# A change to a kernel

A Trainium2 kernel in raw Bass. Each change is traced through the code before it is run; then its result is given, and at the end why.

## The kernel

This version passes the check below. Parts that the changes do not touch are left out, as marked.

~~~python
import concourse.bass as bass
from concourse import mybir
from contextlib import ExitStack
def decoder_layer(nc, x, x_t, ctx, w_qkvo, x_w, x_bias, bv_row, router_t, gu_t, down_t, consts, route_consts, out):
    fp32 = mybir.dt.float32
    fp32r = mybir.dt.float32r
    i32 = mybir.dt.int32
    u32 = mybir.dt.uint32
    ALU = mybir.AluOpType
    ACT = mybir.ActivationFunctionType
    AX = mybir.AxisListType
    B, P, C = x.shape
    KC = C // P
    HEADS = 16
    DH1 = C // HEADS
    DH2 = P // HEADS
    EPS = 1e-5
    Z_EPS = 1e-6
    PAIRS = B // 2
    es = ExitStack()
    with es:
        def sb(name, shape, dt=fp32, stack=es):
            return stack.enter_context(nc.sbuf_tensor(name, shape, dt))
        def ps(name, shape, stack):
            return stack.enter_context(nc.psum_tensor(name, shape, fp32))
        def sem(name):
            return es.enter_context(nc.semaphore(name))
        def wait(eng, s, n):
            if isinstance(n, int) and n <= 0:
                return
            eng.wait_ge(s, n)
        def upto(n, most):
            return min(n, most) if isinstance(n, int) else n
        def over_pairs(eng, body, lag):
            head = (lag + 1) // 2
            for t in range(head):
                for u in range(2):
                    body(t, u)
            with eng.Fori(head, PAIRS) as t:
                for u in range(2):
                    body(t, u)
            for t in range(PAIRS, PAIRS + head):
                for u in range(2):
                    body(t, u)
# ... lines 45 to 50 left out
        ident = cst[:, 0:P]
# ... lines 52 to 60 left out
        zeros = sb("zeros", [P, C])
        zeros_set = sem("zeros_set")
        grouped_zeroed = sem("grouped_zeroed")
        most_blocks = (2 * B * P + gu_t.shape[0] * (P - 1)) // P
        grouped = nc.dram_tensor("grouped", [most_blocks * P, C], fp32)
        expert_rows = nc.dram_tensor("expert_rows", [most_blocks * P, C], fp32)
        with ExitStack() as s1:
            w1 = sb("w1", [P, 4, KC, C], fp32, s1)
            xt_b = sb("xt_b", [P, 2, KC, P], fp32, s1)
# ... lines 70 to 107 left out
            with nc.Block() as block:
                @block.sync
                def _(sp):
                    sp.dma_start(w1[:, 0:3], w_qkvo[:, 0:3]).then_inc(w1_in, 16)
                    sp.dma_start(cst[:], consts).then_inc(consts_in, 16)
                    def load(t, u):
                        wait(sp, v_done, 2 * t + u - 1)
                        sp.dma_start(xt_b[:, u], x_t[:, :, bass.ds((2 * t + u) * P, P)]).then_inc(x_in[u], 16)
                        sp.dma_start(x1[:, bass.ds(2 * t + u, 1), :],
                                     x[bass.ds(2 * t + u, 1), :, :].rearrange("b p c -> p b c")).then_inc(x_in[u], 16)
                    load(0, 0)
                    load(0, 1)
                    sp.dma_start(w1[:, 3], w_qkvo[:, 3]).then_inc(w1_in, 16)
                    with sp.Fori(1, PAIRS) as t:
                        load(t, 0)
                        load(t, 1)
# ... lines 124 to 168 left out
                    def step(t, u):
                        for part, lag in ((project, 0), (keys_values, 1), (output, 2), (numerators, 1)):
                            at = stage(t, u, lag)
                            if at:
                                part(*at)
                    over_pairs(pe, step, 3)
                @block.scalar
                def _(act):
                    def exponent(i, u):
                        n = 2 * i + u
                        act.wait_ge(neg_done, n + 1)
                        act.activation(qk_neg[:, u], qk_neg[:, u], ACT.Exp).then_inc(exp_done, 1)
                    def hold_v(i, u):
                        n = 2 * i + u
                        act.wait_ge(v_done, n + 1)
                        act.wait_ge(ones_set, 1)
                        wait(act, kv_done, n - 1)
                        act.copy(v_one[:, u, :, 0:P], p_v[u][:, :].rearrange("p (m c) -> p m c", m=KC)).then_inc(v_held, 1)
                    def step(t, u):
                        for part, lag in ((exponent, 0), (hold_v, 0)):
                            at = stage(t, u, lag)
                            if at:
                                part(*at)
                    over_pairs(act, step, 3)
                @block.gpsimd
                def _(pool):
                    pool.memset(neg_half[:], -0.5).then_inc(neg_half_set, 1)
                    pool.memset(zeros[:], 0.0).then_inc(zeros_set, 1)
                    pool.wait_ge(zeros_set, 1)
                    pool.dma_start(grouped.ap().rearrange("(n p) c -> p n c", p=P),
                                   zeros[:, :].rearrange("p (o c) -> p o c", o=1).broadcast_to([P, most_blocks, C])
                                   ).then_inc(grouped_zeroed, 16)
                    pool.wait_ge(neg_half_set, 1)
                    def deviation(i, u):
                        n = 2 * i + u
                        pool.wait_ge(ln1_chain, 3 * n + 3)
                        pool.tensor_tensor(rstd1[:, u], ve1[:, u], neg_half[:], ALU.pow).then_inc(rstd_done, 1)
                    def step(t, u):
                        at = stage(t, u, 2)
                        if at:
                            deviation(*at)
                    over_pairs(pool, step, 3)
# ... lines 211 to 261 left out
                    def step(t, u):
                        for part, lag in ((negative_part, 0), (block_diagonal, 1), (feature, 0), (normalise, 3),
                                          (statistics, 2), (divide, 1)):
                            at = stage(t, u, lag)
                            if at:
                                part(*at)
                    over_pairs(dve, step, 3)
                    dve.wait_ge(x1_done, B)
        J = 4
        G = HEADS // J
        ROWS = J * 3 * DH2
        SHIFT = P - ROWS
        T = C
        TC = T // P
        TILES = 2 * G
        SCALE = 1.0 / DH2 ** 0.5
        PART_WRITES = 16 * 5
        STACK_LOADS = 16 * (1 + 3 * J)
        with ExitStack() as s2:
# ... lines 281 to 300 left out
            parts = [nc.dram_tensor(f"parts{u}", [2, 3, J * DH2, G, T], fp32) for u in range(2)]
# ... lines 302 to 344 left out
            with nc.Block() as block:
# ... lines 346 to 375 left out
                    def step(t, u):
                        for part, lag in ((load_ctx, 0), (stack, 1), (write_parts, 0)):
                            at = stage(t, u, lag)
                            if at:
                                part(*at)
# ... lines 381 to 464 left out
                    def step(t, u):
                        new, next_v, old = stage(t, u, 0), stage(t, u, 1), stage(t, u, 3)
                        for g in range(G):
                            rough, final, pv = schedule(t, u, g)
                            for k in range(4 * TC // 2):
                                if rough:
                                    rough_scores(*rough, k)
                                if k % 2 == 0 and final:
                                    scores(*final, k // 2)
                                if k % 2 == 1 and pv:
                                    weighted(*pv, k // 2)
                                if k == 1:
                                    before = stage(t, u, 2) if g else stage(t, u, 3)
                                    if before:
                                        maxima_rows(*before, (g - 1) % G)
                            if g == 1 and new:
                                queries_keys(*new)
                            if g == 2 and next_v:
                                values(*next_v)
                            if g == 3 and old:
                                gather(*old)
                            if g == 0:
                                behind = stage(t, u, 4)
                                if behind:
                                    output2(*behind)
# ... lines 490 to 515 left out
                    def step(t, u):
                        new, old = stage(t, u, 0), stage(t, u, 3)
                        for g in range(G):
                            rough, final, pv = schedule(t, u, g)
                            if final:
                                exponent2(*final, 0)
                            before = stage(t, u, 2) if g else stage(t, u, 3)
                            if before:
                                shift(*before, (g - 1) % G)
                            if final:
                                exponent2(*final, 1)
                            if g == 1 and new:
                                high(*new, 0)
                                high(*new, 1)
                            if g == 2 and old:
                                hold_o(*old)
                    over_pairs(act, step, 4)
                @block.gpsimd
                def _(pool):
                    pool.memset(v_pad[:, :, :, :, :, :].rearrange("p u c a j k -> p (u c a j k)"), 0.0).then_inc(v_preset, 1)
                    pool.memset(m_neg[:, :, :, :].rearrange("p u c k -> p (u c k)").bitcast(fp32), 0.0).then_inc(m_preset, 1)
                    pool.wait_ge(v_preset, 1)
                    for a in range(2):
                        ones = v_pad[:, :, :, :, :, :].rearrange("p u c a j k -> p (u c) a j k")
                        pool.memset(ones[:, :, a, :, 16 * a + DH2:16 * a + 2 * DH2], 1.0).then_inc(v_preset, 1)
                    def deviation2(i, u):
                        n = 2 * i + u
                        pool.wait_ge(ln2_chain, 3 * n + 3)
                        pool.tensor_tensor(rstd2[:, u], ve2[:, u], neg_half[:], ALU.pow).then_inc(rstd2_done, 1)
                    def step(t, u):
                        at = stage(t, u, 4)
                        if at:
                            deviation2(*at)
                    over_pairs(pool, step, 4)
# ... lines 550 to 614 left out
                    def normalise2(i, u):
                        n = 2 * i + u
                        dve.wait_ge(rstd2_done, n + 1)
                        dve.tensor_scalar(x2[:, bass.ds(n, 1), :].rearrange("p b c -> p (b c)"), res2[:, u],
                                          mv2[:, u, 0:1], rstd2[:, u], ALU.subtract, ALU.mult).then_inc(x2_done, 1)
                    def step(t, u):
                        new, next_v, old, behind = stage(t, u, 0), stage(t, u, 1), stage(t, u, 3), stage(t, u, 4)
                        for g in range(G):
                            rough, final, pv = schedule(t, u, g)
                            for k in range(4 * TC // 2):
                                if rough:
                                    maximum(*rough, k)
                            if rough:
                                split_maxima(*rough)
                            if g == 1 and new:
                                low(*new, 0)
                                low(*new, 1)
                            if g == 2 and next_v:
                                hold_v2(*next_v)
                            if g == 3 and old:
                                divide2(*old)
                            if g == 0 and behind:
                                statistics2(*behind)
                            if g == 1 and behind:
                                normalise2(*behind)
                    over_pairs(dve, step, 4)
                    dve.wait_ge(x2_done, B)
        E = gu_t.shape[0]
        F = gu_t.shape[4]
        HALF = F // 2
        FCH = 6
        CW = -(-HALF // 3)
        CHUNKS = [(h * HALF + c * CW, min(CW, HALF - c * CW)) for h in range(2) for c in range(3)]
        BLOCKS = (2 * B * P + E * (P - 1)) // P
        BE = B * E
        with ExitStack() as s3:
            gu = sb("gu", [P, E, KC, 2, F], fp32, s3)
            down = sb("down", [CW, E, FCH, C], fp32, s3)
            rt = sb("rt", [P, KC, E], fp32, s3)
            rc = sb("rc", [P, route_consts.shape[1]], fp32, s3)
            at = 0
            tables = []
            for width in (P, P, BE, E, BE, B * E, E * E, E * E, BLOCKS * E):
                tables.append(rc[:, at:at + width])
                at += width
            earlier_row, ones_pp, earlier_tile, same_expert, expert_no, steps_of_p, before_e, upto_e, block_no = tables
            slot_u = sb("slot_u", [P, 2, B], u32, s3)
            gate = sb("gate", [P, 2, B], fp32, s3)
            block_expert = sb("block_expert", [P, BLOCKS], i32, s3)
            rt_in = sem("rt_in")
            expert_load = sem("expert_load")
            expert_in = sem("expert_in")
            routed = sem("routed")
            with ExitStack() as s3r:
                x2t = sb("x2t", [P, 2, KC, P], fp32, s3r)
# ... lines 670 to 683 left out
                bounds = sb("bounds", [P, 2, E], fp32, s3r)
                pos = sb("pos", [P, B, E], fp32, s3r)
                pos_of = sb("pos_of", [P, 2, B, E], fp32, s3r)
                slot_f = sb("slot_f", [P, 2, B], fp32, s3r)
                behind = sb("behind", [P, BLOCKS, E], fp32, s3r)
                expert_f = sb("expert_f", [P, BLOCKS], fp32, s3r)
                p_t = [ps(f"p_t{i}", [P, KC, P], s3r) for i in range(2)]
                p_l = [ps(f"p_l{i}", [P, E], s3r) for i in range(2)]
                p_pos = ps("p_pos", [P, BE], s3r)
# ... lines 693 to 707 left out
                with nc.Block() as block:
                    @block.sync
                    def _(sp):
                        sp.dma_start(rt[:], router_t).then_inc(rt_in, 16)
                        sp.dma_start(rc[:], route_consts).then_inc(rt_in, 16)
                        for e in range(E):
                            sp.dma_start(gu[:, e], gu_t[e]).then_inc(expert_load, 16)
                            for c, (f, w) in enumerate(CHUNKS):
                                sp.dma_start(down[0:w, e, c], down_t[e, f:f + w, :]).then_inc(expert_load, 16)
                            sp.wait_ge(expert_load, 16 * (1 + FCH) * (e + 1))
                            sp.sem_inc(expert_in, 1)
                    @block.tensor
                    def _(pe):
                        def turn(i, u):
                            n = 2 * i + u
                            wait(pe, x2t_held, n - 1)
                            for c in range(KC):
                                last = pe.transpose(p_t[u][:, c], x2[:, n, c * P:(c + 1) * P], ident)
                            last.then_inc(t2_done, 1)
                        def logits(i, u):
                            n = 2 * i + u
                            pe.wait_ge(x2t_held, n + 1)
                            wait(pe, lg_held, n - 1)
                            for c in range(KC):
                                last = pe.matmul(p_l[u][:, :], x2t[:, u, c], rt[:, c], start=(c == 0), stop=(c == KC - 1))
                            last.then_inc(lg_done, 1)
                        pe.wait_ge(rt_in, 32)
                        for n in range(B + 1):
                            if n < B:
                                turn(n // 2, n % 2)
                            if n:
                                logits((n - 1) // 2, (n - 1) % 2)
                        pe.wait_ge(both_done, 1)
                        both_f = both[:, :, :].rearrange("p b e -> p (b e)")
                        pe.matmul(p_n[:, :], both_f, ones_pp, start=True, stop=True).then_inc(counted, 1)
                        pe.matmul(p_pos[:, :], earlier_row, both_f, start=True, stop=False)
                        pe.wait_ge(tile_n_held, 1)
                        pe.matmul(p_pos[:, :], tile_n[:, :], earlier_tile, start=False, stop=True)
                        pe.matmul(p_tot[:, :], tile_n[:, :], same_expert, start=True, stop=True).then_inc(pos_done, 1)
                    @block.scalar
                    def _(act):
                        for n in range(B):
                            act.wait_ge(t2_done, n + 1)
                            wait(act, lg_done, n - 1)
                            act.copy(x2t[:, n % 2], p_t[n % 2][:, :, :]).then_inc(x2t_held, 1)
                        act.wait_ge(gap_done, 1)
                        act.activation(gap_e[:, :], gap[:, :], ACT.Exp).then_inc(gap_exp, 1)
                        act.wait_ge(counted, 1)
                        act.copy(tile_n[:, :], p_n[:, :]).then_inc(tile_n_held, 1)
                    @block.vector
                    def _(dve):
                        chain = [0]
                        def then(ins):
                            chain[0] += 1
                            ins.then_inc(route_chain, 1)
                            dve.wait_ge(route_chain, chain[0])
# ... lines 764 to 797 left out
                            then(dve.tensor_tensor(pos_of[:, k], pick[:, k], pos[:], ALU.mult))
                            then(dve.tensor_reduce(slot_f[:, k], pos_of[:, k], AX.X, ALU.add))
                        then(dve.tensor_copy(slot_u[:], slot_f[:]))
                        then(dve.tensor_tensor(behind[:], block_no.rearrange("p (n e) -> p n e", e=E),
                                               bounds[:, 1:2, :].broadcast_to([P, BLOCKS, E]), ALU.is_ge))
                        then(dve.tensor_reduce(expert_f[:, :], behind[:], AX.X, ALU.add))
                        then(dve.tensor_scalar(block_expert[:, :], expert_f[:, :], float(E - 1), None, ALU.min))
            with ExitStack() as s3f:
                xg_b = sb("xg_b", [P, 2, C], fp32, s3f)
                xg_t = sb("xg_t", [P, 2, KC, P], fp32, s3f)
                silu_g = sb("silu_g", [P, 2, HALF], fp32, s3f)
                hid = sb("hid", [P, 2, F], fp32, s3f)
                hid_t = sb("hid_t", [CW, FCH, P], fp32, s3f)
                y_b = sb("y_b", [P, 2, C], fp32, s3f)
                p_g = [ps(f"p_g{h}", [P, HALF], s3f) for h in range(2)]
                p_u = [ps(f"p_u{h}", [P, HALF], s3f) for h in range(2)]
                p_ht = [ps(f"p_ht{h}", [CW, 3, P], s3f) for h in range(2)]
                p_out = ps("p_out", [P, C], s3f)
                p_xt = ps("p_xt", [P, KC, P], s3f)
                scattered = sem("scattered")
                xg_in = [sem("xg_in0"), sem("xg_in1")]
                xt3_done = sem("xt3_done")
                xt3_held = sem("xt3_held")
                gu_done = sem("gu_done")
                silu_done = sem("silu_done")
                hid_done = sem("hid_done")
                ht_done = sem("ht_done")
                ht_held = sem("ht_held")
                out_done = sem("out_done")
                y_held = sem("y_held")
                y_out = [sem("y_out0"), sem("y_out1")]
                LAST = BLOCKS - 1
                def over_blocks(eng, body):
                    for n in range(4):
                        body(n // 2, n % 2)
                    with eng.Fori(2, (BLOCKS + 1) // 2 - 1) as i:
                        body(i, 0)
                        body(i, 1)
                    for n in range(2 * ((BLOCKS + 1) // 2 - 1), BLOCKS + 1):
                        body(n // 2, n % 2)
                def is_block(i, u):
                    return not isinstance(i, int) or 2 * i + u < BLOCKS
                def prior(i, u):
                    return (i, 0) if u else (i - 1, 1)
                with nc.Block() as block:
                    @block.gpsimd
                    def _(pool):
                        pool.wait_ge(grouped_zeroed, 16)
                        for b in range(B):
                            for k in range(2):
                                pool.indirect_dma_start(grouped.ap(), bass.IndirectOffsetOnAxis(slot_u[:, k, b:b + 1], 0),
                                                        x2[:, b], None).then_inc(scattered, 16)
                    @block.sync
                    def _(sp):
                        def load(i, u):
                            n = 2 * i + u
                            wait(sp, xt3_done, n - 1)
                            sp.dma_start(xg_b[:, u], grouped.ap()[bass.ds(n * P, P), :]).then_inc(xg_in[u], 16)
                        sp.wait_ge(scattered, 16 * 2 * B)
                        load(0, 0)
                        def step(i, u):
                            n = 2 * i + u
                            if not isinstance(i, int) or n < LAST:
                                load(*((i, 1) if u == 0 else (i + 1, 0)))
                            if not isinstance(i, int) or n >= 1:
                                pi, pu = prior(i, u)
                                m = 2 * pi + pu
                                sp.wait_ge(y_held, m + 1)
                                sp.dma_start(expert_rows.ap()[bass.ds(m * P, P), :], y_b[:, pu]).then_inc(y_out[pu], 16)
                        over_blocks(sp, step)
                        for u in range(2):
                            sp.wait_ge(y_out[u], 16 * ((BLOCKS + 1 - u) // 2))
                    @block.tensor
                    def _(pe):
                        def turn(i, u):
                            n = 2 * i + u
                            pe.wait_ge(xg_in[u], 16 * i + 16)
                            wait(pe, xt3_held, n)
                            for c in range(KC):
                                last = pe.transpose(p_xt[:, c], xg_b[:, u, c * P:(c + 1) * P], ident)
                            last.then_inc(xt3_done, 1)
                        def gate_up(i, u, h, e):
                            n = 2 * i + u
                            if h == 0:
                                pe.wait_ge(xt3_held, n + 1)
                                pe.wait_ge(expert_in, e + 1)
                            wait(pe, hid_done, 2 * n + h - 1)
                            for k, p in enumerate((p_g[h], p_u[h])):
                                for c in range(KC):
                                    last = pe.matmul(p[:, :], xg_t[:, u, c], gu[:, bass.ds(e, 1), c, k, h * HALF:(h + 1) * HALF]
                                                     .rearrange("p e f -> p (e f)"),
                                                     start=(c == 0), stop=(c == KC - 1))
                            last.then_inc(gu_done, 1)
                        def turn_hidden(i, u):
                            n = 2 * i + u
                            for h in range(2):
                                pe.wait_ge(hid_done, 2 * n + h + 1)
                                wait(pe, ht_held, 2 * n + h - 1)
                                for c in range(3):
                                    f, w = CHUNKS[3 * h + c]
                                    last = pe.transpose(p_ht[h][0:w, c], hid[:, u, f:f + w], ident)
                                last.then_inc(ht_done, 1)
                        def down_product(i, u, e):
                            n = 2 * i + u
                            pe.wait_ge(ht_held, 2 * n + 2)
                            wait(pe, y_held, n)
                            for c, (f, w) in enumerate(CHUNKS):
                                last = pe.matmul(p_out[:, :], hid_t[0:w, c], down[0:w, bass.ds(e, 1), c, :]
                                                 .rearrange("p e f -> p (e f)"),
                                                 start=(c == 0), stop=(c == FCH - 1))
                            last.then_inc(out_done, 1)
                        def expert_of(i, u):
                            return pe.value_load(block_expert[0:1, bass.ds(2 * i + u, 1)], min_val=0, max_val=E - 1)
                        def step(i, u):
                            here = is_block(i, u)
                            before = not isinstance(i, int) or 2 * i + u >= 1
                            if here:
                                e = expert_of(i, u)
                                turn(i, u)
                                gate_up(i, u, 0, e)
                            if before:
                                turn_hidden(*prior(i, u))
                            if here:
                                gate_up(i, u, 1, e)
                            if before:
                                down_product(*prior(i, u), expert_of(*prior(i, u)))
                        over_blocks(pe, step)
                    @block.scalar
                    def _(act):
                        def hold_turned(i, u):
                            n = 2 * i + u
                            act.wait_ge(xt3_done, n + 1)
                            wait(act, gu_done, 2 * (n - 1))
                            act.copy(xg_t[:, u], p_xt[:, :, :]).then_inc(xt3_held, 1)
                        def silu(i, u, h):
                            n = 2 * i + u
                            act.wait_ge(gu_done, 2 * n + h + 1)
                            wait(act, hid_done, 2 * n + h - 1)
                            act.activation(silu_g[:, h], p_g[h][:, :], ACT.Silu).then_inc(silu_done, 1)
                        def hold_hidden(i, u, h):
                            n = 2 * i + u
                            act.wait_ge(ht_done, 2 * n + h + 1)
                            if h == 0:
                                wait(act, out_done, n)
                            act.copy(hid_t[:, 3 * h:3 * h + 2], p_ht[h][:, 0:2])
                            act.copy(hid_t[0:CHUNKS[2][1], 3 * h + 2], p_ht[h][0:CHUNKS[2][1], 2]).then_inc(ht_held, 1)
                        def step(i, u):
                            here = is_block(i, u)
                            before = not isinstance(i, int) or 2 * i + u >= 1
                            if here:
                                hold_turned(i, u)
                                silu(i, u, 0)
                            if before:
                                hold_hidden(*prior(i, u), 0)
                                hold_hidden(*prior(i, u), 1)
                            if here:
                                silu(i, u, 1)
                        over_blocks(act, step)
                    @block.vector
                    def _(dve):
                        def hidden(i, u, h):
                            n = 2 * i + u
                            dve.wait_ge(silu_done, 2 * n + h + 1)
                            wait(dve, ht_done, 2 * (n - 1))
                            dve.tensor_tensor(hid[:, u, h * HALF:(h + 1) * HALF], silu_g[:, h], p_u[h][:, :],
                                              ALU.mult).then_inc(hid_done, 1)
                        def hold_y(i, u):
                            n = 2 * i + u
                            dve.wait_ge(out_done, n + 1)
                            wait(dve, y_out[u], 16 * i)
                            dve.tensor_copy(y_b[:, u], p_out[:, :]).then_inc(y_held, 1)
                        def step(i, u):
                            here = is_block(i, u)
                            before = not isinstance(i, int) or 2 * i + u >= 1
                            if here:
                                hidden(i, u, 0)
                                hidden(i, u, 1)
                            if before:
                                hold_y(*prior(i, u))
                        over_blocks(dve, step)
            with ExitStack() as s3c:
                y_rows = sb("y_rows", [P, 4, 2, C], fp32, s3c)
                mix = sb("mix", [P, 2, C], fp32, s3c)
# ... lines 981 to 996 left out
                    def _(pool):
                        def fetch(b):
                            for k in range(2):
                                pool.indirect_dma_start(y_rows[:, b % 4, k], None, expert_rows.ap(),
                                                        bass.IndirectOffsetOnAxis(slot_u[:, k, b:b + 1], 0)
                                                        ).then_inc(y_in[b % 4], 16)
                        for b in range(4):
                            fetch(b)
                        for b in range(B):
                            pool.wait_ge(ve3_done, b + 1)
                            pool.tensor_tensor(rstd3[:, b % 2], ve3[:, b % 2], neg_half[:], ALU.pow).then_inc(rstd3_done, 1)
                            if b + 4 < B:
                                pool.wait_ge(res3_done, b + 1)
                                fetch(b + 4)
# ... lines 1011 to 1039 left out
                    def _(sp):
                        for b in range(B):
                            sp.wait_ge(normed_done, b + 1)
                            sp.dma_start(out[b], normed[:, b % 2]).then_inc(result_out[b % 2], 16)
                        for u in range(2):
                            sp.wait_ge(result_out[u], 16 * (B // 2))
# ... lines 1046 to 1048 left out
    width = P // 8
    block = np.kron(np.eye(P // width, dtype=np.float32), np.ones((width, width), np.float32))
# ... lines 1051 to 1062 left out
def routing_constants(P, B, E, blocks):
    import numpy as np
    f = np.float32
    row, tile, e = np.arange(P), np.repeat(np.arange(B), E), np.tile(np.arange(E), B)
    earlier_row = (row[:, None] < row[None, :]).astype(f)
    earlier_tile = ((e[:, None] == e[None]) & (tile[:, None] < tile[None])).astype(f)
    same_expert = (e[:, None] == np.arange(E)[None]).astype(f)
    flat = [
        e, np.tile(np.arange(B) * P, E),
        (np.arange(E)[None] < np.arange(E)[:, None]).ravel(), (np.arange(E)[None] <= np.arange(E)[:, None]).ravel(),
        np.repeat(np.arange(blocks), E),
    ]
    rows = [np.broadcast_to(x.astype(f), (P, x.size)) for x in flat]
    return np.ascontiguousarray(np.concatenate([earlier_row, np.ones((P, P), f), earlier_tile, same_expert, *rows], axis=1))
def laid_out(inputs):
# ... lines 1078 to 1080 left out
    B, P, C = x.shape
    kc = C // P
    def chunks(w_t):
        return np.ascontiguousarray(w_t.reshape(-1, P, w_t.shape[1]).transpose(1, 0, 2))
# ... lines 1085 to 1092 left out
    d["router_t"] = chunks(a["L0_ffn_router_w"].T)
    gu = np.stack([a["L0_ffn_gate_w"], a["L0_ffn_up_w"]], axis=1)
    e, _, f, _ = gu.shape
    d["gu_t"] = np.ascontiguousarray(gu.reshape(e, 2, f, kc, P).transpose(0, 4, 3, 1, 2))
    d["down_t"] = np.ascontiguousarray(a["L0_ffn_down_w"].transpose(0, 2, 1))
    d["consts"] = constants(P, C)
    d["route_consts"] = routing_constants(P, B, e, (2 * B * P + e * (P - 1)) // P)
    return d
def kernel(**inputs):
# ... lines 1102 to 1105 left out
    B, P, C = arrays["x"].shape
    nc = bacc.Bacc("TRN2", target_bir_lowering=False, num_devices=1)
    args = [nc.dram_tensor(f"in_{name}", a.shape, mybir.dt.from_np(a.dtype), kind="ExternalInput").ap()
            for name, a in arrays.items()]
    out = nc.dram_tensor("out", (B, P, C), mybir.dt.float32, kind="ExternalOutput").ap()
# ... lines 1111 to 1114 left out
~~~

## The check

Each version is built for the chip and then run in the instruction-level simulator with its race detector on. The run must end, and the outputs must be finite and agree with the reference within bounds. A version can fail by a data race, a semaphore race, a deadlock, NaN or inf, wrong values, a read of memory that it has not written, or a refusal by the build. The simulator fills memory that was never written with NaN and refuses most reads of bytes that still belong to an earlier tile.

## Change 1, to the kernel above

~~~diff
--- before.py
+++ after.py
@@ -1,7 +1,7 @@
 import concourse.bass as bass
 from concourse import mybir
 from contextlib import ExitStack
-def decoder_layer(nc, x, x_t, ctx, w_qkvo, x_w, x_bias, bv_row, router_t, gu_t, down_t, consts, route_consts, out):
+def decoder_layer(nc, x, x_t, ctx, w_qkvo, x_w, x_bias, bv_row, router_t, expert_w, consts, route_consts, out):
     fp32 = mybir.dt.float32
     fp32r = mybir.dt.float32r
     i32 = mybir.dt.int32
@@ -61,9 +61,11 @@
         zeros = sb("zeros", [P, C])
         zeros_set = sem("zeros_set")
         grouped_zeroed = sem("grouped_zeroed")
-        most_blocks = (2 * B * P + gu_t.shape[0] * (P - 1)) // P
-        grouped = nc.dram_tensor("grouped", [most_blocks * P, C], fp32)
-        expert_rows = nc.dram_tensor("expert_rows", [most_blocks * P, C], fp32)
+        E = expert_w.shape[0]
+        F = (expert_w.shape[2] - 6 * C) // (2 * KC)
+        BLOCKS = (2 * B * P + E * (P - 1)) // P
+        grouped = nc.dram_tensor("grouped", [BLOCKS * P, C], fp32)
+        expert_rows = nc.dram_tensor("expert_rows", [BLOCKS * P, C], fp32)
         with ExitStack() as s1:
             w1 = sb("w1", [P, 4, KC, C], fp32, s1)
             xt_b = sb("xt_b", [P, 2, KC, P], fp32, s1)
@@ -193,11 +195,6 @@
                 @block.gpsimd
                 def _(pool):
                     pool.memset(neg_half[:], -0.5).then_inc(neg_half_set, 1)
-                    pool.memset(zeros[:], 0.0).then_inc(zeros_set, 1)
-                    pool.wait_ge(zeros_set, 1)
-                    pool.dma_start(grouped.ap().rearrange("(n p) c -> p n c", p=P),
-                                   zeros[:, :].rearrange("p (o c) -> p o c", o=1).broadcast_to([P, most_blocks, C])
-                                   ).then_inc(grouped_zeroed, 16)
                     pool.wait_ge(neg_half_set, 1)
                     def deviation(i, u):
                         n = 2 * i + u
@@ -538,6 +535,11 @@
                     for a in range(2):
                         ones = v_pad[:, :, :, :, :, :].rearrange("p u c a j k -> p (u c) a j k")
                         pool.memset(ones[:, :, a, :, 16 * a + DH2:16 * a + 2 * DH2], 1.0).then_inc(v_preset, 1)
+                    pool.memset(zeros[:], 0.0).then_inc(zeros_set, 1)
+                    pool.wait_ge(zeros_set, 1)
+                    pool.dma_start(grouped.ap().rearrange("(n p) c -> p n c", p=P),
+                                   zeros[:, :].rearrange("p (o c) -> p o c", o=1).broadcast_to([P, BLOCKS, C])
+                                   ).then_inc(grouped_zeroed, 16)
                     def deviation2(i, u):
                         n = 2 * i + u
                         pool.wait_ge(ln2_chain, 3 * n + 3)
@@ -639,31 +641,41 @@
                                 normalise2(*behind)
                     over_pairs(dve, step, 4)
                     dve.wait_ge(x2_done, B)
-        E = gu_t.shape[0]
-        F = gu_t.shape[4]
         HALF = F // 2
         FCH = 6
         CW = -(-HALF // 3)
-        CHUNKS = [(h * HALF + c * CW, min(CW, HALF - c * CW)) for h in range(2) for c in range(3)]
-        BLOCKS = (2 * B * P + E * (P - 1)) // P
+        PADDED = 3 * CW
+        GU_W = KC * 2 * F
+        EXPERT_W = GU_W + FCH * C
         BE = B * E
         with ExitStack() as s3:
-            gu = sb("gu", [P, E, KC, 2, F], fp32, s3)
-            down = sb("down", [CW, E, FCH, C], fp32, s3)
+            w_raw = sb("w_raw", [P, 2, EXPERT_W], fp32, s3)
+            w_hi = sb("w_hi", [P, 2, EXPERT_W], fp32r, s3)
+            w_lo = sb("w_lo", [P, 2, EXPERT_W], fp32r, s3)
             rt = sb("rt", [P, KC, E], fp32, s3)
             rc = sb("rc", [P, route_consts.shape[1]], fp32, s3)
             at = 0
             tables = []
-            for width in (P, P, BE, E, BE, B * E, E * E, E * E, BLOCKS * E):
+            for width in (P, P, BE, E, BE, B * E, E * E, E * E, BLOCKS * (E - 1), BLOCKS * (E - 1)):
                 tables.append(rc[:, at:at + width])
                 at += width
-            earlier_row, ones_pp, earlier_tile, same_expert, expert_no, steps_of_p, before_e, upto_e, block_no = tables
+            earlier_row, ones_pp, earlier_tile, same_expert, expert_no, steps_of_p, before_e, upto_e, block_no, parity = tables
             slot_u = sb("slot_u", [P, 2, B], u32, s3)
             gate = sb("gate", [P, 2, B], fp32, s3)
-            block_expert = sb("block_expert", [P, BLOCKS], i32, s3)
+            block_expert = sb("block_expert", [P, 2, BLOCKS], i32, s3)
+            first_block = sb("first_block", [P, E], i32, s3)
             rt_in = sem("rt_in")
-            expert_load = sem("expert_load")
-            expert_in = sem("expert_in")
+            w_in = [sem("w_in0"), sem("w_in1")]
+            w_high = sem("w_high")
+            w_split = sem("w_split")
+            def load_expert(pool, e):
+                pool.dma_start(w_raw[:, e % 2], expert_w[e]).then_inc(w_in[e % 2], 16)
+            def split_expert(pool, e):
+                u = e % 2
+                pool.wait_ge(w_in[u], 16 * (e // 2) + 16)
+                pool.tensor_scalar(w_hi[:, u], w_raw[:, u], 1.0, 0.0, ALU.mult, ALU.add).then_inc(w_high, 1)
+                pool.wait_ge(w_high, e + 1)
+                pool.tensor_tensor(w_lo[:, u], w_raw[:, u], w_hi[:, u].bitcast(fp32), ALU.subtract).then_inc(w_split, 1)
             routed = sem("routed")
             with ExitStack() as s3r:
                 x2t = sb("x2t", [P, 2, KC, P], fp32, s3r)
@@ -685,8 +697,8 @@
                 pos = sb("pos", [P, B, E], fp32, s3r)
                 pos_of = sb("pos_of", [P, 2, B, E], fp32, s3r)
                 slot_f = sb("slot_f", [P, 2, B], fp32, s3r)
-                behind = sb("behind", [P, BLOCKS, E], fp32, s3r)
-                expert_f = sb("expert_f", [P, BLOCKS], fp32, s3r)
+                behind = sb("behind", [P, 2, BLOCKS, E - 1], fp32, s3r)
+                expert_f = sb("expert_f", [P, 2, BLOCKS], fp32, s3r)
                 p_t = [ps(f"p_t{i}", [P, KC, P], s3r) for i in range(2)]
                 p_l = [ps(f"p_l{i}", [P, E], s3r) for i in range(2)]
                 p_pos = ps("p_pos", [P, BE], s3r)
@@ -710,12 +722,13 @@
                     def _(sp):
                         sp.dma_start(rt[:], router_t).then_inc(rt_in, 16)
                         sp.dma_start(rc[:], route_consts).then_inc(rt_in, 16)
-                        for e in range(E):
-                            sp.dma_start(gu[:, e], gu_t[e]).then_inc(expert_load, 16)
-                            for c, (f, w) in enumerate(CHUNKS):
-                                sp.dma_start(down[0:w, e, c], down_t[e, f:f + w, :]).then_inc(expert_load, 16)
-                            sp.wait_ge(expert_load, 16 * (1 + FCH) * (e + 1))
-                            sp.sem_inc(expert_in, 1)
+                    @block.gpsimd
+                    def _(pool):
+                        load_expert(pool, 0)
+                        load_expert(pool, 1)
+                        split_expert(pool, 0)
+                        load_expert(pool, 2)
+                        split_expert(pool, 1)
                     @block.tensor
                     def _(pe):
                         def turn(i, u):
@@ -798,16 +811,21 @@
                             then(dve.tensor_tensor(pos_of[:, k], pick[:, k], pos[:], ALU.mult))
                             then(dve.tensor_reduce(slot_f[:, k], pos_of[:, k], AX.X, ALU.add))
                         then(dve.tensor_copy(slot_u[:], slot_f[:]))
-                        then(dve.tensor_tensor(behind[:], block_no.rearrange("p (n e) -> p n e", e=E),
-                                               bounds[:, 1:2, :].broadcast_to([P, BLOCKS, E]), ALU.is_ge))
-                        then(dve.tensor_reduce(expert_f[:, :], behind[:], AX.X, ALU.add))
-                        then(dve.tensor_scalar(block_expert[:, :], expert_f[:, :], float(E - 1), None, ALU.min))
+                        then(dve.tensor_copy(first_block[:, :], bounds[:, 0]))
+                        then(dve.tensor_tensor(behind[:, 0], block_no.rearrange("p (n e) -> p n e", e=E - 1),
+                                               bounds[:, 1:2, 0:E - 1].broadcast_to([P, BLOCKS, E - 1]), ALU.is_ge))
+                        then(dve.tensor_tensor(behind[:, 1], behind[:, 0], parity.rearrange("p (n e) -> p n e", e=E - 1),
+                                               ALU.mult))
+                        then(dve.tensor_reduce(expert_f[:, :, :], behind[:], AX.X, ALU.add))
+                        then(dve.tensor_copy(block_expert[:], expert_f[:]))
             with ExitStack() as s3f:
                 xg_b = sb("xg_b", [P, 2, C], fp32, s3f)
-                xg_t = sb("xg_t", [P, 2, KC, P], fp32, s3f)
+                xt_hi = sb("xt_hi", [P, 2, KC, P], fp32r, s3f)
+                xt_lo = sb("xt_lo", [P, 2, KC, P], fp32r, s3f)
                 silu_g = sb("silu_g", [P, 2, HALF], fp32, s3f)
-                hid = sb("hid", [P, 2, F], fp32, s3f)
-                hid_t = sb("hid_t", [CW, FCH, P], fp32, s3f)
+                hid = sb("hid", [P, 2, 2, PADDED], fp32, s3f)
+                ht_hi = sb("ht_hi", [CW, FCH, P], fp32r, s3f)
+                ht_lo = sb("ht_lo", [CW, FCH, P], fp32r, s3f)
                 y_b = sb("y_b", [P, 2, C], fp32, s3f)
                 p_g = [ps(f"p_g{h}", [P, HALF], s3f) for h in range(2)]
                 p_u = [ps(f"p_u{h}", [P, HALF], s3f) for h in range(2)]
@@ -817,7 +835,10 @@
                 scattered = sem("scattered")
                 xg_in = [sem("xg_in0"), sem("xg_in1")]
                 xt3_done = sem("xt3_done")
+                xt3_high = sem("xt3_high")
                 xt3_held = sem("xt3_held")
+                hid_padded = sem("hid_padded")
+                ht_high = sem("ht_high")
                 gu_done = sem("gu_done")
                 silu_done = sem("silu_done")
                 hid_done = sem("hid_done")
@@ -847,6 +868,12 @@
                             for k in range(2):
                                 pool.indirect_dma_start(grouped.ap(), bass.IndirectOffsetOnAxis(slot_u[:, k, b:b + 1], 0),
                                                         x2[:, b], None).then_inc(scattered, 16)
+                        for e in range(2, E):
+                            if e + 1 < E:
+                                load_expert(pool, e + 1)
+                            start = pool.value_load(first_block[0:1, e - 1:e], min_val=1, max_val=BLOCKS)
+                            pool.wait_ge(out_done, start)
+                            split_expert(pool, e)
                     @block.sync
                     def _(sp):
                         def load(i, u):
@@ -876,17 +903,21 @@
                             for c in range(KC):
                                 last = pe.transpose(p_xt[:, c], xg_b[:, u, c * P:(c + 1) * P], ident)
                             last.then_inc(xt3_done, 1)
+                        def weights(w, buf, at, width):
+                            return w[:, bass.ds(buf, 1), at:at + width].rearrange("p e f -> p (e f)")
                         def gate_up(i, u, h, e):
                             n = 2 * i + u
                             if h == 0:
                                 pe.wait_ge(xt3_held, n + 1)
-                                pe.wait_ge(expert_in, e + 1)
+                                pe.wait_ge(w_split, pe.value_load(block_expert[0:1, 0, bass.ds(n, 1)], min_val=0,
+                                                                  max_val=E - 1) + 1)
                             wait(pe, hid_done, 2 * n + h - 1)
                             for k, p in enumerate((p_g[h], p_u[h])):
-                                for c in range(KC):
-                                    last = pe.matmul(p[:, :], xg_t[:, u, c], gu[:, bass.ds(e, 1), c, k, h * HALF:(h + 1) * HALF]
-                                                     .rearrange("p e f -> p (e f)"),
-                                                     start=(c == 0), stop=(c == KC - 1))
+                                for r, (xt, w) in enumerate(((xt_lo, w_hi), (xt_hi, w_lo), (xt_hi, w_hi))):
+                                    for c in range(KC):
+                                        last = pe.matmul(p[:, :], xt[:, u, c],
+                                                         weights(w, e, (c * 2 + k) * F + h * HALF, HALF),
+                                                         start=(r == 0 and c == 0), stop=(r == 2 and c == KC - 1))
                             last.then_inc(gu_done, 1)
                         def turn_hidden(i, u):
                             n = 2 * i + u
@@ -894,20 +925,19 @@
                                 pe.wait_ge(hid_done, 2 * n + h + 1)
                                 wait(pe, ht_held, 2 * n + h - 1)
                                 for c in range(3):
-                                    f, w = CHUNKS[3 * h + c]
-                                    last = pe.transpose(p_ht[h][0:w, c], hid[:, u, f:f + w], ident)
+                                    last = pe.transpose(p_ht[h][:, c], hid[:, u, h, c * CW:(c + 1) * CW], ident)
                                 last.then_inc(ht_done, 1)
                         def down_product(i, u, e):
                             n = 2 * i + u
                             pe.wait_ge(ht_held, 2 * n + 2)
                             wait(pe, y_held, n)
-                            for c, (f, w) in enumerate(CHUNKS):
-                                last = pe.matmul(p_out[:, :], hid_t[0:w, c], down[0:w, bass.ds(e, 1), c, :]
-                                                 .rearrange("p e f -> p (e f)"),
-                                                 start=(c == 0), stop=(c == FCH - 1))
+                            for r, (ht, w) in enumerate(((ht_lo, w_hi), (ht_hi, w_lo), (ht_hi, w_hi))):
+                                for c in range(FCH):
+                                    last = pe.matmul(p_out[:, :], ht[:, c], weights(w, e, GU_W + c * C, C)[0:CW],
+                                                     start=(r == 0 and c == 0), stop=(r == 2 and c == FCH - 1))
                             last.then_inc(out_done, 1)
                         def expert_of(i, u):
-                            return pe.value_load(block_expert[0:1, bass.ds(2 * i + u, 1)], min_val=0, max_val=E - 1)
+                            return pe.value_load(block_expert[0:1, 1, bass.ds(2 * i + u, 1)], min_val=0, max_val=1)
                         def step(i, u):
                             here = is_block(i, u)
                             before = not isinstance(i, int) or 2 * i + u >= 1
@@ -921,35 +951,35 @@
                                 gate_up(i, u, 1, e)
                             if before:
                                 down_product(*prior(i, u), expert_of(*prior(i, u)))
+                        pe.wait_ge(hid_padded, 1)
                         over_blocks(pe, step)
                     @block.scalar
                     def _(act):
-                        def hold_turned(i, u):
+                        def high_turned(i, u):
                             n = 2 * i + u
                             act.wait_ge(xt3_done, n + 1)
                             wait(act, gu_done, 2 * (n - 1))
-                            act.copy(xg_t[:, u], p_xt[:, :, :]).then_inc(xt3_held, 1)
+                            act.copy(xt_hi[:, u], p_xt[:, :, :]).then_inc(xt3_high, 1)
                         def silu(i, u, h):
                             n = 2 * i + u
                             act.wait_ge(gu_done, 2 * n + h + 1)
                             wait(act, hid_done, 2 * n + h - 1)
                             act.activation(silu_g[:, h], p_g[h][:, :], ACT.Silu).then_inc(silu_done, 1)
-                        def hold_hidden(i, u, h):
+                        def high_hidden(i, u, h):
                             n = 2 * i + u
                             act.wait_ge(ht_done, 2 * n + h + 1)
                             if h == 0:
                                 wait(act, out_done, n)
-                            act.copy(hid_t[:, 3 * h:3 * h + 2], p_ht[h][:, 0:2])
-                            act.copy(hid_t[0:CHUNKS[2][1], 3 * h + 2], p_ht[h][0:CHUNKS[2][1], 2]).then_inc(ht_held, 1)
+                            act.copy(ht_hi[:, 3 * h:3 * h + 3], p_ht[h][:, :, :]).then_inc(ht_high, 1)
                         def step(i, u):
                             here = is_block(i, u)
                             before = not isinstance(i, int) or 2 * i + u >= 1
                             if here:
-                                hold_turned(i, u)
+                                high_turned(i, u)
                                 silu(i, u, 0)
                             if before:
-                                hold_hidden(*prior(i, u), 0)
-                                hold_hidden(*prior(i, u), 1)
+                                high_hidden(*prior(i, u), 0)
+                                high_hidden(*prior(i, u), 1)
                             if here:
                                 silu(i, u, 1)
                         over_blocks(act, step)
@@ -959,8 +989,22 @@
                             n = 2 * i + u
                             dve.wait_ge(silu_done, 2 * n + h + 1)
                             wait(dve, ht_done, 2 * (n - 1))
-                            dve.tensor_tensor(hid[:, u, h * HALF:(h + 1) * HALF], silu_g[:, h], p_u[h][:, :],
+                            dve.tensor_tensor(hid[:, u, h, 0:HALF], silu_g[:, h], p_u[h][:, :],
                                               ALU.mult).then_inc(hid_done, 1)
+                        def low_turned(i, u):
+                            n = 2 * i + u
+                            dve.wait_ge(xt3_high, n + 1)
+                            wait(dve, gu_done, 2 * (n - 1))
+                            dve.tensor_tensor(xt_lo[:, u], p_xt[:, :, :], xt_hi[:, u].bitcast(fp32),
+                                              ALU.subtract).then_inc(xt3_held, 1)
+                        def low_hidden(i, u, h):
+                            n = 2 * i + u
+                            dve.wait_ge(ht_high, 2 * n + h + 1)
+                            if h == 0:
+                                wait(dve, out_done, n)
+                            at = slice(3 * h, 3 * h + 3)
+                            dve.tensor_tensor(ht_lo[:, at], p_ht[h][:, :, :], ht_hi[:, at].bitcast(fp32),
+                                              ALU.subtract).then_inc(ht_held, 1)
                         def hold_y(i, u):
                             n = 2 * i + u
                             dve.wait_ge(out_done, n + 1)
@@ -970,10 +1014,16 @@
                             here = is_block(i, u)
                             before = not isinstance(i, int) or 2 * i + u >= 1
                             if here:
+                                low_turned(i, u)
                                 hidden(i, u, 0)
+                            if before:
+                                low_hidden(*prior(i, u), 0)
+                                low_hidden(*prior(i, u), 1)
+                            if here:
                                 hidden(i, u, 1)
                             if before:
                                 hold_y(*prior(i, u))
+                        dve.memset(hid[:, :, :, HALF:PADDED], 0.0).then_inc(hid_padded, 1)
                         over_blocks(dve, step)
             with ExitStack() as s3c:
                 y_rows = sb("y_rows", [P, 4, 2, C], fp32, s3c)
@@ -1070,7 +1120,7 @@
     flat = [
         e, np.tile(np.arange(B) * P, E),
         (np.arange(E)[None] < np.arange(E)[:, None]).ravel(), (np.arange(E)[None] <= np.arange(E)[:, None]).ravel(),
-        np.repeat(np.arange(blocks), E),
+        np.repeat(np.arange(blocks), E - 1), np.tile(1 - 2 * (np.arange(E - 1) % 2), blocks),
     ]
     rows = [np.broadcast_to(x.astype(f), (P, x.size)) for x in flat]
     return np.ascontiguousarray(np.concatenate([earlier_row, np.ones((P, P), f), earlier_tile, same_expert, *rows], axis=1))
@@ -1093,8 +1143,13 @@
     d["router_t"] = chunks(a["L0_ffn_router_w"].T)
     gu = np.stack([a["L0_ffn_gate_w"], a["L0_ffn_up_w"]], axis=1)
     e, _, f, _ = gu.shape
-    d["gu_t"] = np.ascontiguousarray(gu.reshape(e, 2, f, kc, P).transpose(0, 4, 3, 1, 2))
-    d["down_t"] = np.ascontiguousarray(a["L0_ffn_down_w"].transpose(0, 2, 1))
+    gu = gu.reshape(e, 2, f, kc, P).transpose(0, 4, 3, 1, 2).reshape(e, P, -1)
+    half, cw = f // 2, -(-f // 6)
+    down = np.zeros((e, 2, 3 * cw, C), np.float32)
+    down[:, :, :half] = a["L0_ffn_down_w"].transpose(0, 2, 1).reshape(e, 2, half, C)
+    padded = np.zeros((e, P, 6, C), np.float32)
+    padded[:, :cw] = down.reshape(e, 6, cw, C).transpose(0, 2, 1, 3)
+    d["expert_w"] = np.concatenate([gu, padded.reshape(e, P, 6 * C)], axis=2)
     d["consts"] = constants(P, C)
     d["route_consts"] = routing_constants(P, B, e, (2 * B * P + e * (P - 1)) // P)
     return d
~~~

### Trace

1. The diff, hunk by hunk.
- Signature: `gu_t`, `down_t` become `expert_w`, laid out as [E, P, EXPERT_W].
- `E`, `F`, `BLOCKS` are derived early and size `grouped` and `expert_rows`.
- The zero fill of `grouped` (`zeros_set`, `grouped_zeroed`) moves from the first Pool block to the second.
- Resident `gu`, `down` become two-slot `w_raw`, `w_hi`, `w_lo`, with `w_in[2]`, `w_high`, `w_split`, `load_expert` and `split_expert`. `block_expert` gains a parity plane, and `first_block` is new.
- SP weight loads go, with `expert_load` and `expert_in`. Pool gets load 0, load 1, split 0, load 2, split 1.
- Routing: `behind` and `expert_f` have E-1 columns and two planes.
- Experts: `xt_hi/lo`, `ht_hi/lo`, padded `hid`, `xt3_high`, `ht_high`, `hid_padded`. Pool streams experts 2 to E-1. PE does three products. ACT makes the high parts and DVE the low parts.
- Host: parity table and padded `expert_w`.

2. Does F come back right? The row width is KC·2·F + 6·C, so `(expert_w.shape[2] - 6 * C) // (2 * KC)` returns F. The gate/up order is (c, k, f), and the PE offset `(c * 2 + k) * F + h * HALF` follows it. The down rows are (chunk, C) at `GU_W + c * C`, restricted to `[0:CW]`. The layouts agree.

3. Is `grouped` zeroed before the scatter? `zeros` is filled, waited for by `zeros_set`, and then read by the DMA. Pool still runs `pool.wait_ge(grouped_zeroed, 16)` before the first scatter, and `zeros` sits on the outer stack. The move is closed by that wait.

4. Space. Per partition the new weights take 3·2·EXPERT_W·4 bytes, against E expert copies before. The concrete C, F and E are not printed, so no total can be formed.

5. Routing values. For expert count e, `behind` counts the i < E-1 whose end is at or below the block, so the result lies in 0 to E-1 without a clamp. Parity weights +1, -1, +1 sum to 1 for e=1, 0 for e=2 and 1 for e=3: slot e % 2, in the range `max_val=1`. Both planes are written, plane 1 after plane 0 through `then`, which waits for each instruction.

6. When may Pool overwrite `w_hi` and `w_lo`? Expert e takes the slot of e-2. `first_block[e-1]` is the start of e-1, taking `bounds[:, 0]` as the starts (its computation is left out, though the `before_e` and `upto_e` tables suggest it). That equals the end of e-2. `pool.wait_ge(out_done, start)` means every down product of e-2 has finished, and gate/up precedes that product on PE. The overwrite of the split buffers is ordered.

7. Does that wait form a cycle? At the first block n of expert e, PE waits for `w_split` at e+1 before `down_product` of n-1. By then `out_done` can reach n-1. Pool needs first_block[e-1]. If expert e-1 has at least one block, that is at most n-1 and the loop progresses. An expert e-1 with no block would need n and stop, and an expert 0 with no block would give `start` 0 below `min_val=1`. Whether the drawn inputs leave an expert with no block cannot be read; with random routing over 2·B·P assignments it is improbable.

8. Now `w_raw`, first trip. Pool issues load 0 (slot 0, w_in[0]) and load 1 (slot 1, w_in[1]). `split_expert(pool, 0)` waits w_in[0] ≥ 16, writes `w_hi[:, 0]`, waits w_high ≥ 1, then issues `pool.tensor_tensor(w_lo[:, u], w_raw[:, u], w_hi[:, u].bitcast(fp32), ALU.subtract).then_inc(w_split, 1)`. This last instruction reads all of `w_raw[:, 0]`. The very next line is `load_expert(pool, 2)`, a DMA writing `w_raw[:, 0]`.
What orders the write after that read? The w_high wait covers only the `tensor_scalar`. The completion of the subtract is `w_split` = 1, and Pool never waits on `w_split`; `load_expert` contains no wait at all.

9. Can Pool queue order stand in for it? The Trainium skill's GPSIMD page says consecutive Pool instructions are not a barrier between the Q7 cores: a core starts the next instruction when its own share is done while others may still be working. The DMA page says SWDGE descriptors come from a pair of those cores. So these pages do not rule out that the descriptors go out while another core still reads its partitions of `w_raw`. No printed line closes the gap.

10. A middle trip. For e=2, `load_expert(3)` writes slot 1, last read by split 1 in the previous Block; many scatters and a block boundary lie between. For e=3, `load_expert(4)` writes slot 0 directly after split 2, whose subtract reads slot 0: the same gap, if E > 4. On the last trip, e=E-1, there is no load. The `w_in` counts are sound: slot 0 reaches 16, then 32 for e=2, each waited for before the next load on that semaphore.

11. Expert pipeline, PSUM. `p_xt` is written by `turn(n)` after `xt3_held` ≥ n, read by ACT after `xt3_done`, then by DVE after `xt3_high`: one reader at a time. `p_ht[h]` is likewise transposed after `ht_held` ≥ 2n+h-1, then read by ACT, then by DVE after `ht_high`. `p_g` and `p_u` keep the `hid_done` wait. Bank sharing is serialised.

12. SBUF reuse. `xt_hi[u]` for n waits gu_done ≥ 2(n-1), meaning block n-2 is consumed; DVE's low read precedes it through `xt3_held`. `ht_hi` and `ht_lo` wait out_done ≥ n at h=0, and h=1 follows in queue order. `hid` padding is set by the memset and guarded by `hid_padded` ≥ 1. Every transposed column is written.

13. Step n across engines: PE turn, gate 0, hidden transposes of n-1, gate 1, down n-1; ACT high, silu 0, high hidden twice, silu 1; DVE low, hidden 0, low hidden twice, hidden 1, hold_y. Each wait names something issued earlier, for n=0, n=1 and the tail BLOCKS alike. No cycle.

14. Operands. DVE subtractions take one PSUM and one SBUF input, and Pool touches only SBUF. The matmul pairs fp32r with fp32r. HALF may be an odd moving width; the Trainium skill does not say whether fp32r restricts that, so a refusal remains a small open possibility.

15. Weighing. The foremost fault is the unordered reload of `w_raw[:, 0]` after split 0: a read by Pool and a DMA write with no semaphore between them, met on every run in the routing block. The stall of step 7 would need an expert with no block and would come later. The doubt is whether the detector counts Pool's program order as ordering its own read before its DMA. The forecast is a data race on `w_raw`.

Verdict before the run: it fails with a data race (chance of passing: 40 in 100).

### Result

The version failed with a data race.

~~~text
RaceCondition: Single-core race (core 0)
WRITE(w_raw) without proper synchronization with prior op READ(w_raw) which is Pool instruction #49, but this WRITE is only synchronized with Pool instructions through #48. The current op is SDMA packets on SWDGE queue 0 (qPoolDynamic) engines 0,1,2,3,4,5,6,7,8,9,10,11,12,13,14,15 (#3 on engine 0).
Prior Instruction I-3127 :  PL TensorTensor wait:S[w_high]>=1 out=[dt.float32r@w_lo_set:[[8576, 128], [1, 4288]]] in=[dt.float32@w_raw_set:[[8576, 128], [1, 4288]], dt.float32@w_hi_set:[[8576, 128], [1, 4288]]] op=AluOpType.subtract  update:S[w_split]++1
Current Instruction I-3128 :  PL DMACopy out=[dt.float32@w_raw_set:[[8576, 128], [1, 4288]]] in=[dt.float32@in_expert_w_set+1097728:[[4288, 128], [1, 4288]]] queue=qPoolDynamic mode=Copy oob_is_err=True cce_op=AluOpType.bypass single_packet=False ant_dge_precooked=False  update:S[w_in0]+=16
~~~

## Trying a fix

Step 8 found it: the prior READ, I-3127 (Pool #49), is split 0's subtract, and the WRITE, I-3128, is load 2's DMA. Synchronization through #48 covers only `w_high`. Step 10's load 4 repeats the gap if E > 4, so `load_expert` must wait for `w_split` to reach e-1.

~~~diff
--- before.py
+++ after.py
@@ -670,4 +670,5 @@
             w_split = sem("w_split")
             def load_expert(pool, e):
+                wait(pool, w_split, e - 1)
                 pool.dma_start(w_raw[:, e % 2], expert_w[e]).then_inc(w_in[e % 2], 16)
             def split_expert(pool, e):
~~~

Load e reuses the slot read by split e-2, whose subtract brings `w_split` to e-1. The helper skips loads 0 and 1, and every later wait names a split already issued on Pool, so it adds no cycle and no space. It also orders the next write of `w_hi` after the subtract that read it. An expert with no block, the fp32r split's accuracy or a fault later in the expert pipeline may still show, since the run stopped at load 2. Chance of passing: 77 in 100.

The patched version passed the check.

The run confirms that a wait on `w_split` closes the reported race and that nothing it had hidden fails this check; the patched version was not run on a chip. The patch cures the fault. It gives up issuing a refill before the subtract on its slot has finished. Since the wait sits in `load_expert`, the reload of slot 0 that step 10 found is mended too.

## Why change 1 failed

A DMA that Pool issues is not ordered after a Pool compute instruction's read by issue order; it needs a wait that implies the reader's completion, on the reader's own semaphore or on something ordered after that completion, or an explicit drain on Pool. The rule comes from the message. Before the change no slot was refilled: each expert had its own place in `gu` and `down`, loaded once.

The two pages that step 9 cites do not show the hazard on the chip. Whether the DMA's first bytes would overtake a slow core's reads is not run.

The trace in hindsight. The forecast of a data race on `w_raw` was right. Step 8 decided it: "Pool never waits on `w_split`".

Step 1 is false in "`behind` and `expert_f` have E-1 columns and two planes": `expert_f` is `[P, 2, BLOCKS]`, and only `behind` has E-1 columns.

The message settles the doubt in step 15: Pool's program order does not count. The pass of the patched version closes step 14's fear of a refusal. Steps 6 and 7 rested on `bounds`, whose computation is left out. Step 7's stall, which needs an expert with no block, was not met in the passing run. Step 10's later reload of slot 0 is real only if E > 4, and there the patched version asks `w_split` >= 3.

To carry over. When a Pool DMA refills a buffer that a Pool compute instruction has just read, find the explicit drain on Pool or the wait that implies that last reader's completion, on its own semaphore or through something ordered after it; a wait on the instruction before it, or issue order, does not order the refill.
